# A change to a kernel

A Trainium2 kernel in raw Bass. Each change is traced through the code before it is run; then its result is given, and at the end why.

## The inputs

From the reference program:

~~~python
kernel_name = 'mk_metaformer_d2_conv_nchw256_r4_a5b920'
~~~

The reference program's inputs, by name, type and shape:

~~~text
x: float32 [16, 64, 56, 56]
L0_conv_w_l: float32 [1, 16, 3, 3, 3]
L0_conv_b_l: float32 [1]
L0_conv_w_r: float32 [1, 16, 3, 3, 3]
L0_conv_b_r: float32 [1]
L0_ffn_Wg: float32 [64, 8]
L0_ffn_bg: float32 [8]
L0_ffn_W1: float32 [8, 64, 256]
L0_ffn_b1: float32 [8, 256]
L0_ffn_W2: float32 [8, 256, 64]
L0_ffn_b2: float32 [8, 64]
L1_conv_weights: float32 [36864, 1]
L1_conv_real_scaling_factor: float32 [1, 64, 1, 1]
L1_ffn_Wr: float32 [64, 8]
L1_ffn_br: float32 [8]
L1_ffn_W1: float32 [8, 64, 128]
L1_ffn_b1: float32 [8, 128]
L1_ffn_W2: float32 [8, 128, 64]
L1_ffn_b2: float32 [8, 64]
L1_ffn_gamma: float32 [64]
L1_ffn_beta: float32 [64]
~~~

## The kernel

This version passes the check below. Parts that the changes do not touch are left out, as marked.

~~~python
from contextlib import ExitStack
import concourse.bass as bass
from concourse import mybir
F32 = mybir.dt.float32
F32R = mybir.dt.float32r
BF16 = mybir.dt.bfloat16
I32 = mybir.dt.int32
ALU = mybir.AluOpType
ACT = mybir.ActivationFunctionType
AX = mybir.AxisListType
P = 128
T, C, HH, WW = 16, 64, 56, 56
PIX = HH * WW
NP = T // 2
ROWS = 8
KT = HH // ROWS
NT = NP * KT
TW = ROWS * WW
SUB = 4
GW = TW // SUB
HALF = 16
# ... lines 22 to 29 left out
ST = 32
DT = NT - ST
CHUNK = 8
NCH = ST // CHUNK
CG = CHUNK * SUB * 2
NPR = E * (E - 1) // 2
BT = 256
NB = -(-((ST * TW * 2 + NPR * (BT - 1)) // BT) // 4) * 4
ROWW = C + 2
SUBW = 2 * ROWW + 2 * E
PWC = H0 + 2 * CH0 * C + 2 * CH0 + 1
ZF = NB * BT * ROWW // P // NT
# ... lines 42 to 44 left out
def build(nc, A, out):
    top = ExitStack()
    semaphores = []
    def sem(ctx, name):
        s = ctx.enter_context(nc.semaphore(name))
        semaphores.append(s)
        return s
    def sbuf(ctx, name, shape, dt=F32):
        return ctx.enter_context(nc.sbuf_tensor(name, shape, dt))
    def psum(ctx, name, shape, dt=F32):
# ... lines 55 to 61 stand in the diff
    WT = dram("scr_wtok", [DT, 2 * E, TW])
    ROWS_OF = dram("scr_rows", [ST, GW, SUB * SUBW])
    XS = dram("scr_sorted", [NB * BT, ROWW])
    YS = dram("scr_sorted_out", [NB * BT, C])
    PID = dram("scr_pair_of_block", [GW, 2], I32)
    XN4 = dram("scr_xn4", [NT, P, TW])
    IDX = dram("scr_idx", [NP, 4], I32)
    WSEL = dram("scr_wsel", [NP, 4])
# ... lines 70 to 74 left out
    def tile(x, n):
        return x[:, bass.ds(n, 1), :].rearrange("p o w -> p (o w)")
    def exists(n):
        return not isinstance(n, int) or 0 <= n < NT
    def rows(ap):
        return ap.rearrange("p (r w) -> p r w", w=WW)
    def wait(engine, s, value):
        if not isinstance(value, int) or value > 0:
            engine.wait_ge(s, value)
# ... lines 84 to 87 left out
    def every_tile(engine, step, unit, lag):
        for i in units(engine, NT // unit):
            for m in range(unit):
                step(unit * i + m, m)
        for m in range(lag):
            step(NT + m, m)
    class Norm:
        def __init__(self, ctx, tag, nx, nv, depth=2, group=0, xc=None, split=None):
# ... lines 96 to 99 left out
            if split:
                self.sq_hi = sbuf(ctx, tag + "_sq_hi", [P, depth, TW], F32R)
                self.sq_lo = sbuf(ctx, tag + "_sq_lo", [P, depth, TW], F32R)
                self.squared_hi, self.squared_lo = sem(ctx, tag + "_squared_hi"), sem(ctx, tag + "_squared_lo")
# ... lines 104 to 108 left out
            self.centred, self.squared, self.var_ready, self.seeded = (
                sem(ctx, tag + s) for s in ("_centred", "_squared", "_var_ready", "_seeded"))
            self.seed_squared, self.q_done, self.g_done, self.normed = (
                sem(ctx, tag + s) for s in ("_seed_squared", "_q_done", "_g_done", "_normed"))
# ... lines 113 to 118 left out
        def pe_centre(self, pe, n, m, x):
            b = self.at(m, self.nx)
            wait(pe, self.normed, self.freed(n, m, self.nx))
# ... lines 122 to 170 left out
        def dve_scale(self, dve, n, m, dst, accum=None, half_gamma=-0.5):
            dve.wait_ge(self.g_done, n + 1)
            xc, g = self.xc[:, self.at(m, self.nx), 0:TW], self.g[:, self.at(m, self.depth)]
            dve.scalar_tensor_tensor(out=dst, in0=xc, scalar=half_gamma, in1=g, op0=ALU.mult, op1=ALU.mult,
                                     accum_out=accum).then_inc(self.normed, 1)
        def dve_norm(self, dve, n, m, eps, dst, accum=None):
            self.dve_newton(dve, n, m, eps)
            self.dve_scale(dve, n, m, dst, accum)
    with top:
        moe0 = ExitStack()
        gates = ExitStack()
        pb = [sbuf(gates, f"gate_rows{h}", [4 * GM, HH + 2, WW]) for h in range(2)]
# ... lines 183 to 188 stand in the diff
            SW = TW // 4
            gw = sbuf(ctx, "gate_w", [P, 3, GS])
            xn = sbuf(ctx, "xn1", [P, 4, TW])
            gp = sbuf(ctx, "gate_part", [P, 2, 4, SW])
            gps = psum(ctx, "gate_psum", [P, 2, 512])
            ln = Norm(ctx, "ln1", 4, 2)
            zero = sbuf(ctx, "zero", [P, ZF])
            zero_set, cleared = sem(ctx, "p1_zero"), sem(ctx, "p1_cleared")
            consts, eps_set, x_in, added = (sem(ctx, "p1_" + s) for s in ("consts", "eps", "x", "added"))
            part_ready, part_copied = sem(ctx, "p1_part"), sem(ctx, "p1_part_copied")
            xn_stored = [sem(ctx, f"p1_xn_stored{b}") for b in range(4)]
            gp_stored = [sem(ctx, f"p1_gp_stored{b}") for b in range(2)]
            with nc.Block() as block:
                @block.sync
                def _(sp):
# ... lines 204 to 226 stand in the diff
                    sp.dma_start(gw[:], A["gate_w"]).then_inc(consts, 16)
# ... lines 228 to 242 stand in the diff
                        h, jj = divmod(j, 4)
                        sp.dma_start(pb[h][GM * jj:GM * (jj + 1), 1:HH + 1, :].rearrange("p (x r) w -> p x (r w)", r=2),
                                     GPART[KT * j:KT * (j + 1)].rearrange("k (q g) w -> g (k q) w", g=GS)[0:GM])\
                            .then_inc(loaded, 16)
                    sp.wait_ge(cleared, 16 * NT)
                    for b in range(4):
                        sp.wait_ge(xn_stored[b], 32 * NT // 4)
                    for b in range(2):
                        sp.wait_ge(gp_stored[b], 16 * NT // 8)
                @block.tensor
                def _(pe):
                    pe.wait_ge(consts, 48)
                    def gate(n, m):
                        pe.wait_ge(ln.normed, n + 1)
                        wait(pe, part_copied, n - 1)
                        for tap in (1, 0, 2):
                            to, fro = slice(max(0, 1 - tap), WW - max(0, tap - 1)), slice(max(0, tap - 1), WW - max(0, 1 - tap))
                            for q in range(4):
                                o = rows(gps[GS * q:GS * (q + 1), m % 2, 0:SW])
                                src = rows(xn[:, m % 4, SW * q:SW * (q + 1)])
                                mm = pe.matmul(o[:, :, to], gw[:, tap, :], src[:, :, fro], start=(tap == 1), stop=(tap == 2))
                        mm.then_inc(part_ready, 1)
                    def step(n, m):
                        if exists(n):
                            if isinstance(n, int):
                                pe.wait_ge(x_in, 16 if n == 0 else 32)
                            elif m == 0:
                                pe.wait_ge(x_in, 2 * n + 32)
                            ln.pe_centre(pe, n, m, tile(X, n))
                        if exists(n - 1):
                            ln.pe_var(pe, n - 1, m - 1)
                        if exists(n - 3):
                            gate(n - 3, m - 3)
                    every_tile(pe, step, UNIT, 3)
                @block.scalar
                def _(act):
                    act.wait_ge(eps_set, 2)
                    def copy_part(n, m):
                        act.wait_ge(part_ready, n + 1)
                        if m % 4 == 0:
                            wait(act, gp_stored[m // 4], 2 * (n - m))
                        act.activation(gp[:, m // 4, m % 4], gps[:, m % 2, 0:SW], ACT.Copy).then_inc(part_copied, 1)
                    def step(n, m):
                        if exists(n):
                            ln.act_square(act, n, m)
                        if exists(n - 1):
                            ln.act_seed(act, n - 1, m - 1, 0)
                        if exists(n - 4):
                            copy_part(n - 4, (m - 4) % UNIT)
                    every_tile(act, step, UNIT, 4)
                @block.vector
                def _(dve):
                    dve.memset(EPS[:, 0:1], EPS_C).then_inc(eps_set, 1)
                    dve.memset(EPS[:, 1:2], EPS_T).then_inc(eps_set, 1)
                    def step(n, m):
                        ln.dve_newton(dve, n, m, EPS_C)
                        wait(dve, xn_stored[m % 4], 8 * (n - m % 4))
                        wait(dve, part_ready, n - 3)
                        wait(dve, added, n - 3)
                        ln.dve_scale(dve, n, m, xn[:, m % 4])
                    every_tile(dve, step, UNIT, 0)
                @block.gpsimd
                def _(pool):
                    pool.memset(zero[:], 0.0).then_inc(zero_set, 1)
                    def step(n, m):
                        pool.wait_ge(ln.normed, n + 1)
                        x = tile(X, n)
                        pool.tensor_tensor(x, x, xn[:, m % 4], ALU.add).then_inc(added, 1)
# ... lines 311 to 330 stand in the diff
                            sp.dma_start(Z[KT:KT + NT].rearrange("(f h k) c w -> h k c f w", h=2, k=KT)[h, k],
                                         z[C * h:C * h + C, :, k, :]).then_inc(stored, 16)
                        sp.dma_start(Z[k], pair_rows(NP - 1)[:, k]).then_inc(stored, 16)
                        sp.dma_start(Z[KT + NT + k], pair_rows(0)[:, k]).then_inc(stored, 16)
                    sp.wait_ge(stored, 16 * 4 * KT)
                @block.gpsimd
                def _(pool):
                    pool.memset(gt[:], 0.0).then_inc(zeroed, 1)
                @block.vector
                def _(dve):
# ... lines 341 to 347 stand in the diff
                            dve.tensor_tensor(z[:, f, k], bps[:, f, 0:TW], z[:, f, k], ALU.mult).then_inc(gated, 1)
                @block.tensor
                def _(pe):
                    pe.wait_ge(loaded, 16 * (4 + NP))
                    pe.wait_ge(zeroed, 5)
                    def gate_sum(k):
# ... lines 354 to 362 left out
                    for k in range(KT):
# ... lines 364 to 366 left out
                        for f in range(4):
                            if k >= 1:
                                pe.wait_ge(gated, 4 * (k - 1) + f + 1)
                            pe.matmul(bps[:, f, 0:TW], gbc[:, f, :], gt[:, k % 2], start=True, stop=True).then_inc(spread, 1)
                @block.scalar
                def _(act):
                    act.wait_ge(zeroed, 5)
                    act.wait_ge(loaded, 16 * (4 + NP))
# ... lines 375 to 379 left out
        gates.close()
        LG = sbuf(moe0, "logits", [GW, DT * SUB * 2, E])
        pos = sbuf(moe0, "position", [GW, ST * SUB * 2], I32)
        pw = sbuf(moe0, "pair_weights", [GW, ST * SUB * 2, 2])
        hs = sbuf(moe0, "hidden", [P, 2 * CH0, 2, TW])
        onehot = hs[0:GW].rearrange("p k a w -> p (k a w)").bitcast(BF16)\
            .rearrange("p (c j g) -> p c j g", c=NCH, j=NPR)
        rank = sbuf(moe0, "rank", [GW, NCH, CG])
        ends = sbuf(moe0, "scan_ends", [GW, NCH, NPR])
# ... lines 389 to 403 stand in the diff
                at = ROWW * im + C
                pool.tensor_copy(rows_[:, :, at:at + 2],
                                 pw[:, 16 * j:16 * j + 16, :].rearrange("p (q i) v -> p q i v", i=2)[:, :, im])\
# ... lines 407 to 415 stand in the diff
            rg = sbuf(ctx, "rows_gate", [P, SUBW])
            bg = sbuf(ctx, "b_gate", [GW, SUB * 2, E])
            code_of = sbuf(ctx, "pair_code", [GW, NPR])
            xn = sbuf(ctx, "xn2", [P, 4, TW])
            raw = sbuf(ctx, "rows", [GW, 2, SUB, SUBW])
            lgs = sbuf(ctx, "sparse_logits", [GW, 2, CG, E])
# ... lines 422 to 446 left out
            ln = Norm(ctx, "ln2", 3, 2)
            consts, prepared, shifted, added, rows_ready, raw_done, lg_done, rank_done = (
                sem(ctx, "p3_" + s) for s in ("consts", "prepared", "shifted", "added", "rows_ready", "raw", "lg_done", "rank"))
            place_done, counted, thp_done, pid_out = (sem(ctx, "p3_" + s) for s in ("place", "counted", "tanh", "pid"))
            z_in = [sem(ctx, f"p3_z{b}") for b in range(2)]
            xn_stored = [sem(ctx, f"p3_xn_stored{b}") for b in range(4)]
            raw_stored = [sem(ctx, f"p3_raw_stored{b}") for b in range(2)]
# ... lines 454 to 463 left out
            with nc.Block() as block:
                @block.sync
                def _(sp):
                    def load(n, b):
                        def gated(tile_of, a, c0, c1):
                            return Z[tile_of:tile_of + 4, 2 * HALF * a + c0:2 * HALF * a + c1].rearrange("k c w -> c k w")
                        left, right = (0, HALF), (HALF, 2 * HALF)
                        sp.dma_start(win[C:P, b], Z[n + KT:n + KT + 4].rearrange("k c w -> c k w")).then_inc(z_in[b], 16)
                        sp.dma_start(win[0:HALF, b], gated(n + KT, 1, *left)).then_inc(z_in[b], 16)
                        sp.dma_start(win[HALF:2 * HALF, b], gated(n, 1, *right)).then_inc(z_in[b], 16)
                        sp.dma_start(win[2 * HALF:3 * HALF, b], gated(n + 2 * KT, 0, *left)).then_inc(z_in[b], 16)
                        sp.dma_start(win[3 * HALF:C, b], gated(n + KT, 0, *right)).then_inc(z_in[b], 16)
                    sp.dma_start(sel[:], A["shift_sel"]).then_inc(consts, 16)
                    sp.dma_start(rg[:], A["rows_gate"]).then_inc(consts, 16)
                    sp.dma_start(bg[:].rearrange("p s e -> p (s e)"), A["b_gate"].partition_broadcast(GW))\
                        .then_inc(consts, 16)
# ... lines 480 to 489 stand in the diff
                        if 0 <= n - 6 < ST:
                            sp.wait_ge(raw_done, 2 * (n - 6) + 2)
                            sp.dma_start(ROWS_OF[n - 6], raw[:, n % 2].rearrange("p s w -> p (s w)"))\
                                .then_inc(raw_stored[n % 2], 16)
                    for b in range(4):
                        sp.wait_ge(xn_stored[b], 16 * DT // 4)
                    for b in range(2):
                        sp.wait_ge(raw_stored[b], 16 * ST // 2)
                    sp.wait_ge(place_done, PLACE_STEPS)
                    sp.dma_start(PID, pidi[:]).then_inc(pid_out, 16)
                    sp.wait_ge(pid_out, 16)
                @block.gpsimd
                def _(pool):
# ... lines 503 to 515 stand in the diff
                    def shift(n):
                        if n % 4 == 0:
                            pe.wait_ge(z_in[n // 4 % 2], 80 * (n // 8 + 1))
                        pe.matmul(dps[:, 0:TW], sel[:], win[:, n // 4 % 2, n % 4], start=True, stop=True).then_inc(shifted, 1)
                    def count_rows():
                        pe.wait_ge(place_done, COUNT_STEPS)
# ... lines 522 to 529 left out
                    def rows_of(n):
                        pe.wait_ge(ln.normed, n + 1)
                        for h in range(2):
                            wait(pe, raw_done, 2 * n + h - 1)
                            for s in range(2):
                                cols = slice(GW * (2 * h + s), GW * (2 * h + s) + GW)
                                if n < ST:
                                    mm = pe.matmul(rows_half(h)[:, s], xn[:, n % 4, cols], rg[:], start=True, stop=True)
                                else:
                                    mm = pe.matmul(rows_half(h)[:, s, 2 * ROWW:], xn[:, n % 4, cols], rg[:, 2 * ROWW:],
# ... lines 540 to 542 left out
                    for n in range(NT + 4):
                        if 0 <= n - 2 < NT:
                            ln.pe_var(pe, n - 2, n - 2)
                        if n < NT:
                            pe.wait_ge(added, n + 1)
                            ln.pe_centre(pe, n, n, tile(X, n))
# ... lines 549 to 555 left out
                def _(act):
                    def copy_rows(n):
                        wait(act, lg_done, n - 1)
                        wait(act, raw_stored[n % 2], 16 * (min(n, ST) // 2))
                        for h in range(2):
                            act.wait_ge(rows_ready, 2 * n + h + 1)
                            if n < ST:
                                act.activation(raw[:, n % 2, 2 * h:2 * h + 2], rows_half(h), ACT.Copy).then_inc(raw_done, 1)
                            else:
                                act.activation(raw[:, n % 2, 2 * h:2 * h + 2, 2 * ROWW:], rows_half(h)[:, :, 2 * ROWW:],
                                               ACT.Copy).then_inc(raw_done, 1)
                    for n in range(NT + 5):
                        if 0 <= n - 1 < NT:
                            ln.act_square(act, n - 1, n - 1)
                        if 0 <= n - 2 < NT:
                            ln.act_seed(act, n - 2, n - 2, 1)
# ... lines 572 to 577 left out
                def _(dve):
# ... lines 579 to 583 left out
                    def keep_logits(n):
                        dve.wait_ge(raw_done, 2 * n + 2)
                        if n < ST:
                            k = n % CHUNK * SUB * 2
                            to = lgs[:, n // CHUNK % 2, k:k + SUB * 2, :]
                        else:
                            to = LG[:, (n - ST) * SUB * 2:(n - ST + 1) * SUB * 2, :]
                        dve.tensor_tensor(to.rearrange("p (s i) e -> p s (i e)", i=2), raw[:, n % 2, :, 2 * ROWW:],
                                          bg[:].rearrange("p (s i) e -> p s (i e)", i=2), ALU.add).then_inc(lg_done, 1)
                    def norm(n):
                        ln.dve_newton(dve, n, n, EPS_T)
                        wait(dve, rows_ready, 2 * (n - 3))
                        if n - 4 >= ST:
                            dve.wait_ge(xn_stored[n % 4], 16 * ((n - ST) // 4))
                        ln.dve_scale(dve, n, n, xn[:, n % 4])
# ... lines 599 to 644 left out
                    def place_step(s):
# ... lines 646 to 649 left out
                        c, t = divmod(s - BASED, 3)
                        k, v = divmod(s - PLACED, 2)
# ... lines 652 to 706 left out
                    for n in range(NT + 6):
                        if n < NT:
                            x = tile(X, n)
                            dve.wait_ge(shifted, n + 1)
                            dve.tensor_tensor(x, x, dps[:, 0:TW], ALU.add).then_inc(added, 1)
# ... lines 712 to 715 left out
                        c, k = divmod(n - CHUNK - 6, CHUNK)
# ... lines 717 to 723 left out
        G = 2 * SUB * 2
        w1 = sbuf(moe0, "w1", [P, E * H0])
        w2 = sbuf(moe0, "w2", [P, E, CH0, C])
        b1 = sbuf(moe0, "b1", [P, E, CH0])
        b2 = sbuf(moe0, "b2", [P, E])
        S = sbuf(moe0, "tokens", [P, 2, TW])
        WB = sbuf(moe0, "w_bc", [P, 2, E, TW])
        countdown = sbuf(moe0, "countdown", [GW, G, E])
        key = sbuf(moe0, "key", [GW, G, E])
        chosen = sbuf(moe0, "chosen", [GW, 2, G, E])
        rest = sbuf(moe0, "rest", [GW, G, E])
        best = sbuf(moe0, "best", [GW, 2, G])
        first = sbuf(moe0, "first", [GW, G])
        gap = sbuf(moe0, "gap", [GW, G])
        th = sbuf(moe0, "th", [GW, G])
        w12 = sbuf(moe0, "w12", [GW, 2, G])
        ident = sbuf(moe0, "ident", [P, P])
        wst = sbuf(moe0, "w_stage", [GW, 2, SUB, 32])
        wtt = sbuf(moe0, "w_strips", [P, 2, GW])
        wps = psum(moe0, "w_psum", [P, 2, 512])
        consts, prepared, top2_done, tanh_done, transposed, copied = (
            sem(moe0, "p4_" + s) for s in ("consts", "prepared", "top2", "tanh", "transposed", "copied"))
        tok_in = [sem(moe0, f"p4_tok{b}") for b in range(2)]
        wb_in = [sem(moe0, f"p4_wb{b}") for b in range(2)]
        wt_stored = [sem(moe0, f"p4_wt_stored{b}") for b in range(2)]
# ... lines 749 to 755 left out
        def load_tokens(sp, n, b):
            sp.dma_start(S[:, b], XN2[bass.ds(n, 1)].rearrange("o p w -> (o p) w")).then_inc(tok_in[b], 16)
        def load_weights(sp, n, b):
            for a in range(2):
                sp.dma_start(WB[C * a:C * a + C, b], WT[bass.ds(n, 1), E * a:E * a + E]
                             .rearrange("o e w -> (o e) w").partition_broadcast(C)).then_inc(wb_in[b], 16)
        def store_weights(sp, u):
            for b in range(2):
                sp.wait_ge(copied, 2 * u + b + 1)
                for s in range(SUB):
                    sp.dma_start(WT[bass.ds(2 * u + b, 1), :, GW * s:GW * (s + 1)]
# ... lines 767 to 777 left out
        def copy_weights(act, u):
            for b in range(2):
                act.wait_ge(transposed, 2 * u + 2)
                wait(act, wt_stored[b], 16 * SUB * u)
# ... lines 782 to 786 left out
        def top2_step(dve, u, s):
            L = LG[:, bass.ds(u * G, G), :]
# ... lines 789 to 819 left out
        with ExitStack() as ctx:
            pr = sbuf(ctx, "weighted", [P, 2, TW])
            wpb = sbuf(ctx, "block_weights", [P, 4, PWC])
            tkb = sbuf(ctx, "block_rows", [P, 4, 2, ROWW])
# ... lines 824 to 831 left out
            up_done, gelu_done, down_done, weighted, summed = (
                sem(ctx, "p4_" + s) for s in ("up", "gelu", "down", "weighted", "summed"))
            pid_in, turned, turned_in = (sem(ctx, "p4s_" + s) for s in ("pid", "turned", "turned_added"))
            turn, share_done, xs_done, b_up, b_gelu, b_down, ys_done, back, part_done, yo_done = (
                sem(ctx, "p4s_" + s) for s in ("turn", "share", "xs", "up", "gelu", "down", "ys", "back", "part", "yo"))
            wp_in = [sem(ctx, f"p4s_w{b}") for b in range(4)]
            tk_in = [sem(ctx, f"p4s_tok{b}") for b in range(4)]
            y_out = [sem(ctx, f"p4s_y{b}") for b in range(2)]
            got = [sem(ctx, f"p4s_got{b}") for b in range(4)]
            D1 = NU // 2
            ONE = SUB * SUBW
            flat = move[:].rearrange("p b t w -> p (b t w)")
            def gathered(k):
                return flat[:, (k % 4) * SUB * 2 * C:(k % 4 + 1) * SUB * 2 * C]
# ... lines 846 to 858 left out
            def every_block(engine, step):
                for i in range(2):
                    for m in range(4):
                        step(4 * i + m, m)
                with engine.Fori(2, NB // 4 - 2) as i:
                    for m in range(4):
                        step(4 * i + m, m)
                for m in range(8):
                    step(NB - 8 + m, m % 4)
                step(NB, 0)
            def turned_at(u, k, late):
                g, r = divmod(16 * (u - D1) + k - 3 - late, 3)
                return g if r == 0 and 0 <= g < ST - 1 else None
# ... lines 872 to 881 stand in the diff
                                       yo[:, n % 2].rearrange("p s c -> p (s c)")).then_inc(y_out[n % 2], 16)
                    for b in range(2):
                        pool.wait_ge(y_out[b], 16 * NB // 2)
                    for k in range(ST):
                        wait(pool, turned, k - 3)
                        for g in range(SUB * 2):
                            i = SUB * 2 * k + g
                            pool.indirect_dma_start(gathered(k)[:, C * g:C * g + C], None, YS,
                                                    bass.IndirectOffsetOnAxis(pos[:, i:i + 1], 0)).then_inc(got[k % 4], 16)
                @block.sync
                def _(sp):
                    def refill(u, b):
                        n = 2 * u + b
                        sp.wait_ge(wt_stored[b], 16 * SUB * (u + 2))
# ... lines 896 to 899 left out
                    def load_rows(n, b):
                        sp.dma_start(tkb[:, b].rearrange("p s w -> p (s w)"),
                                     XS.rearrange("(n p s) c -> n p (s c)", p=P, s=2)[bass.ds(n, 1)]
                                     .rearrange("o p w -> (o p) w")).then_inc(tk_in[b], 16)
                    def load_block(n, b):
                        pair = sp.value_load(pidr[0:1, bass.ds(n, 1)], min_val=0, max_val=NPR - 1)
                        sp.dma_start(wpb[:, b], A["pair_w"][bass.ds(pair, 1)].rearrange("o p w -> (o p) w"))\
                            .then_inc(wp_in[b], 16)
                    def step(n, m):
                        if isinstance(n, int) and n == NB:
                            return
                        if not isinstance(n, int) or n + 5 < NB:
                            sp.wait_ge(share_done, n + 2)
                            sp.wait_ge(turn, n + 2)
                            load_rows(n + 5, (m + 1) % 4)
                        if in_blocks(n + 3):
                            wait(sp, ys_done, n)
                            load_block(n + 3, (m + 3) % 4)
# ... lines 918 to 926 left out
                    for b in range(2):
                        sp.wait_ge(wt_stored[b], 16 * SUB)
                        load_weights(sp, b, b)
                    for u in units(sp, D1 - 1):
                        store_weights(sp, u + 1)
                        for b in range(2):
                            refill(u, b)
# ... lines 934 to 940 stand in the diff
                    load_rows(3, 3)
                    refill(D1 - 1, 1)
                    sp.wait_ge(share_done, 1)
                    sp.wait_ge(turn, 1)
                    load_rows(4, 0)
                    every_block(sp, step)
# ... lines 947 to 951 left out
                def _(pe):
# ... lines 953 to 974 left out
                    def turn_back(g):
                        pe.wait_ge(got[g % 4], 16 * SUB * 2 * (g // 4 + 1))
                        wait(pe, turned_in, g)
                        for s in range(SUB):
# ... lines 979 to 981 left out
                    def body(u, ahead=True, last=False):
                        for k in range(2 * E):
# ... lines 984 to 989 left out
                            elif ahead:
# ... lines 991 to 1026 left out
                    def step(n, m):
                        if in_blocks(n + 2):
                            tokens_wait(n + 2, m + 2)
                        for c in range(CH0):
                            if in_blocks(n + 1):
                                block_up(n + 1, m + 1, c)
                        if in_blocks(n + 2):
                            turn_tokens(n + 2, m + 2)
                        for c in range(CH0):
                            if in_blocks(n):
                                block_down(n, m, c)
                        if in_blocks(n - 1):
                            turn_out(n - 1, (m - 1) % 4)
# ... lines 1040 to 1044 left out
                    body(D1 - 1, ahead=False)
# ... lines 1046 to 1053 left out
                    every_block(pe, step)
# ... lines 1055 to 1057 left out
                    turn_back(ST - 1)
                @block.scalar
                def _(act):
                    def body(u, top2=True, ahead=True):
                        for k in range(4 * E):
                            e, c = divmod(k % SN, CH0)
# ... lines 1064 to 1067 left out
                            if k == 2 * CH0 + 1 and ahead:
# ... lines 1069 to 1082 left out
                    def step(n, m):
                        if in_blocks(n - 1):
                            block_out(n - 1, (m - 1) % 4)
                        for c in range(CH0):
                            if in_blocks(n + 1):
                                block_gelu(n + 1, m + 1, c)
# ... lines 1089 to 1095 left out
                    every_block(act, step)
# ... lines 1097 to 1099 left out
                def _(dve):
# ... lines 1101 to 1104 left out
                    def body(u, top2=True):
                        for k in range(2 * E):
                            b, e = divmod(k, E)
                            n = 2 * u + b
                            x = tile(X, ST + n)
# ... lines 1110 to 1141 left out
                    def step(n, m):
                        if in_blocks(n + 2):
                            keep_tokens(n + 2, m + 2)
                        if in_blocks(n - 1):
                            weigh_rows(n - 1, (m - 1) % 4)
# ... lines 1147 to 1157 left out
                    every_block(dve, step)
                    for u in range(D1, NU):
                        body(u, u + 2 < NU)
                    add_back(ST - 1)
        moe0.close()
        with ExitStack() as ctx:
# ... lines 1164 to 1174 left out
            consts, signed, zeroed, pad_hi_done, pad_lo_done, conv_done, x3_done = (
                sem(ctx, "p5_" + s) for s in ("consts", "signed", "zeroed", "pad_hi", "pad_lo", "conv", "x3"))
            average_ready = sem(ctx, "p5_average")
            stored = [sem(ctx, f"p5_stored{b}") for b in range(2)]
# ... lines 1179 to 1183 left out
            def every_step(engine, step):
                for i in units(engine, NP // 2 - 1):
                    for m in range(V):
                        step(V * i + m, m)
                for m in range(V):
                    step(NT - V + m, m)
            with nc.Block() as block:
                @block.sync
                def _(sp):
# ... lines 1193 to 1195 left out
                    def store(n, m):
                        sp.wait_ge(ln4.normed, n + 1)
                        sp.dma_start(XN4[bass.ds(n, 1)].rearrange("o p w -> (o p) w"), xn4[:, m % 2])\
# ... lines 1199 to 1203 left out
                def _(pe):
                    pe.wait_ge(average_ready, 1)
                    def conv(n, m):
                        pair, k = divmod(m, KT)
# ... lines 1208 to 1210 left out
                        for t9 in range(9):
                            dy, dx = divmod(t9, 3)
# ... lines 1213 to 1219 left out
                    def step(n, m):
                        if exists(n + LEAD):
                            ln3.pe_centre(pe, n + LEAD, m + LEAD, tile(X, n + LEAD))
                        conv(n, m)
                        if exists(n - 2):
                            ln4.pe_var(pe, n - 2, m)
                        if exists(n - 1):
                            centre4(n - 1, m + 1)
                        if exists(n + LEAD):
                            ln3.pe_var(pe, n + LEAD, m + LEAD)
# ... lines 1230 to 1236 left out
                    every_step(pe, step)
# ... lines 1238 to 1241 left out
                def _(act):
                    act.activation(AVGR[:], AVG[:], ACT.Copy).then_inc(average_ready, 1)
                    def step(n, m):
                        if exists(n + LEAD):
                            ln3.act_square(act, n + LEAD, m + LEAD)
                        if exists(n - 2):
                            ln4.act_seed(act, n - 2, m, 1)
                        if exists(n - 1):
                            ln4.act_square(act, n - 1, m + 1)
                        if exists(n + LEAD):
                            ln3.act_seed(act, n + LEAD, m + LEAD, 0)
# ... lines 1253 to 1259 left out
                    every_step(act, step)
# ... lines 1261 to 1264 left out
                def _(dve):
                    for border in borders(pad_hi):
                        dve.memset(border, 0.0).then_inc(zeroed, 1)
                    def norm3(n, m):
                        pair, k = divmod(m, KT)
                        wait(dve, pad_lo_done, n - 1)
                        ln3.dve_norm(dve, n, m, EPS_C, xn3[:, m % 2])
                        dve.wait_ge(ln3.normed, n + 1)
# ... lines 1273 to 1276 left out
                    def norm4(n, m):
                        wait(dve, stored[m % 2], past_stores(n, m))
                        ln4.dve_norm(dve, n, m, EPS_T, xn4[:, m % 2], accum=MSUM[:, bass.ds(n, 1)])
                    def past_stores(n, m):
                        return 8 * (n - m % 2)
                    def step(n, m):
                        if exists(n - 1) and exists(n + LEAD - 1):
                            norm3(n + LEAD - 1, (m + LEAD - 1) % V)
                        dve.wait_ge(conv_done, n + 1)
                        x = tile(X, n)
                        dve.scalar_tensor_tensor(out=x, in0=cps[:, m % 2, 0:TW], scalar=sf[:, 0:1], in1=x,
                                                 op0=ALU.mult, op1=ALU.add).then_inc(x3_done, 1)
                        if exists(n - 2):
                            norm4(n - 2, m)
# ... lines 1291 to 1293 left out
                    every_step(dve, step)
# ... lines 1295 to 1297 left out
                def _(pool):
                    for border in borders(pad_lo):
                        pool.memset(border, 0.0).then_inc(zeroed, 1)
                    def lo3(n, m):
                        pair, k = divmod(m, KT)
# ... lines 1303 to 1308 left out
                    def step(n, m):
                        if exists(n + LEAD):
                            ln3.pool_square_lo(pool, n + LEAD, m + LEAD)
                        if exists(n - 1) and exists(n + LEAD - 1):
                            lo3(n + LEAD - 1, (m + LEAD - 1) % V)
                        if exists(n - 1):
                            ln4.pool_square_lo(pool, n - 1, m + 1)
# ... lines 1316 to 1318 left out
                    every_step(pool, step)
                    ln4.pool_square_lo(pool, NT - 1, 1)
        with ExitStack() as ctx:
            wr = sbuf(ctx, "w_route", [P, E])
            br = sbuf(ctx, "b_route", [NP, 2, E])
            ones = sbuf(ctx, "ones8", [NP, NP])
            ms = sbuf(ctx, "mean", [P, NP])
            ms2 = sbuf(ctx, "mean_scaled", [P, NP])
            names = ("lg", "shift", "ex", "rw", "rs", "ex2", "rank", "beats", "tmp", "iota")
            t3 = {n: sbuf(ctx, "r_" + n, [NP, 2, E]) for n in names}
            mx, sm, ri = (sbuf(ctx, "r_" + n, [NP, 2]) for n in ("mx", "sm", "ri"))
            loads, scale = sbuf(ctx, "r_loads", [NP, E]), sbuf(ctx, "r_scale", [NP, E])
            pick = sbuf(ctx, "r_pick", [NP, 2, 2])
            pidx = sbuf(ctx, "r_pidx", [NP, 2, 2])
            pidi = sbuf(ctx, "r_pidi", [NP, 2, 2], I32)
            dd, ee, wse = (sbuf(ctx, "r_" + n, [NP, 2]) for n in ("dd", "ee", "wse"))
            wsel = sbuf(ctx, "r_wsel", [NP, 2, 2])
            lp = [psum(ctx, f"r_lg{a}", [NP, 512]) for a in range(2)]
            ldp = psum(ctx, "r_ldp", [NP, 512])
            consts, s_v, s_mm, s_a, s_out = (sem(ctx, "p6_" + s) for s in ("consts", "v", "mm", "a", "out"))
# ... lines 1339 to 1425 left out
        with ExitStack() as ctx:
# ... lines 1427 to 1451 left out
            (consts, idx_in, w2_sum, w2_mean, w2_done, b2_mm, b2_a, b2_done, up_done, gelu_done, down_done, u_done,
             squared, var_done, seeded, q_done, q2_done, g_done, normed, scaled, out_done) = (
                sem(ctx, "p7_" + s) for s in (
                    "consts", "idx", "w2sum", "w2mean", "w2", "b2mm", "b2a", "b2", "up", "gelu", "down", "u",
                    "squared", "var", "seeded", "q", "q2", "g", "normed", "scaled", "out"))
            w_in = [sem(ctx, f"p7_w{b}") for b in range(2)]
            tok_in = [[sem(ctx, f"p7_tok{b}_{k}") for k in range(KT)] for b in range(2)]
            stored = [sem(ctx, f"p7_stored{b}") for b in range(2)]
# ... lines 1460 to 1471 left out
            with nc.Block() as block:
                @block.sync
                def _(sp):
                    sp.dma_start(idr[:], IDX.rearrange("(o j) s -> o (j s)", o=1)).then_inc(idx_in, 16)
                    def load_weights(p, b):
                        for q in range(4):
# ... lines 1478 to 1485 left out
                            sp.dma_start(b2r[C * a:C * a + C, b, s:s + 1],
                                         A["b2_l1"][bass.ds(e, 1)].rearrange("o c u -> (o c) u")).then_inc(w_in[b], 16)
# ... lines 1488 to 1495 left out
                    def pair(p, b, last):
# ... lines 1497 to 1501 left out
                        for k in range(KT):
                            if not last:
                                if exists(p - 1):
                                    sp.wait_ge(normed, KT * (p - 1) + k + 1)
# ... lines 1506 to 1612 left out
                def _(dve):
# ... lines 1614 to 1643 left out
                    def finish(p, b, k):
                        n, v = KT * p + k, (KT * b + k) % 2
                        dve.wait_ge(g_done, n + 1)
                        dve.scalar_tensor_tensor(out=nrm[:, v], in0=u[:, b, k], scalar=hgam[:, 0:1], in1=g[:, v],
                                                 op0=ALU.mult, op1=ALU.mult).then_inc(normed, 1)
                        dve.wait_ge(normed, n + 1)
# ... lines 1650 to 1682 left out
        for im in range(2):
# ... lines 1684 to 1703 left out
    for im in range(2):
# ... lines 1705 to 1707 left out
    for im in range(2):
# ... lines 1709 to 1712 left out
    for im in range(2):
# ... lines 1714 to 1754 left out
~~~

## The check

Each version is built for the chip and then run in the instruction-level simulator with its race detector on. The run must end, and the outputs must be finite and agree with the reference within bounds. A version can fail by a data race, a semaphore race, a deadlock, NaN or inf, wrong values, a read of memory that it has not written, or a refusal by the build. The simulator fills memory that was never written with NaN and refuses most reads of bytes that still belong to an earlier tile.

## Change 1, to the kernel above

~~~diff
--- before.py
+++ after.py
@@ -55,7 +55,6 @@
         return ctx.enter_context(nc.psum_tensor(name, shape, dt))
     def dram(name, shape, dt=F32):
         return nc.dram_tensor(name, shape, dt).ap()
-    XLR = dram("scr_xlr", [NT, 4 * HALF, TW])
     GPART = dram("scr_gate_part", [NT, P, TW // 4])
     Z = dram("scr_gated", [NT + 2 * KT, 4 * HALF, TW])
     XN2 = dram("scr_xn2", [DT, P, TW])
@@ -183,6 +182,7 @@
         gs = sbuf(gates, "gate_sel", [4 * GM, 2, 3, 2 * T])
         gb = sbuf(gates, "gate_bias", [2 * T, 1])
         gbc = sbuf(gates, "gate_bc", [P, 4, P])
+        z = sbuf(gates, "gated", [P, 4, KT, TW])
         loaded = sem(gates, "gates_loaded")
         with ExitStack() as ctx:
             UNIT = 8
@@ -204,23 +204,25 @@
                     def load(n, tiles):
                         sp.dma_start(X[:, bass.ds(n, tiles), :], A["x"][bass.ds(n, tiles)].rearrange("k p w -> p k w"))\
                             .then_inc(x_in, 16)
-                    def step(n, m):
-                        if exists(n):
-                            sp.dma_start(XS.rearrange("(p q) c -> p (q c)", p=P)[:, bass.ds(n * ZF, ZF)], zero[:])\
+                    def step(n):
+                        if n < NT:
+                            sp.dma_start(XS.rearrange("(p q) c -> p (q c)", p=P)[:, ZF * n:ZF * (n + 1)], zero[:])\
                                 .then_inc(cleared, 16)
-                        if m == 0 and exists(n) and exists(n - UNIT):
+                        if n % UNIT == 0 and UNIT <= n < NT:
                             sp.wait_ge(x_in, 2 * n + 16)
                             load(n, UNIT)
-                        if exists(n - UNIT):
-                            sp.wait_ge(ln.normed, n - UNIT + 1)
+                        d = n - UNIT
+                        if d >= 0:
+                            j, k = divmod(d, KT)
+                            sp.wait_ge(ln.normed, d + 1)
                             for a in range(2):
-                                sp.dma_start(XLR[bass.ds(n - UNIT, 1), 2 * HALF * a:2 * HALF * (a + 1)]
-                                             .rearrange("o c w -> (o c) w"),
-                                             xn[C * a:C * a + 2 * HALF, m % 4]).then_inc(xn_stored[m % 4], 16)
-                        if m % 4 == 3 and exists(n - UNIT):
-                            sp.wait_ge(part_copied, n - UNIT + 1)
-                            sp.dma_start(GPART[bass.ds(n - UNIT - 3, 4)].rearrange("n p w -> p n w"), gp[:, m // 4])\
-                                .then_inc(gp_stored[m // 4], 16)
+                                to = C * (j % 2) + 2 * HALF * a
+                                sp.dma_start(z[to:to + 2 * HALF, j // 2, k], xn[C * a:C * a + 2 * HALF, d % 4])\
+                                    .then_inc(xn_stored[d % 4], 16)
+                            if d % 4 == 3:
+                                sp.wait_ge(part_copied, d + 1)
+                                sp.dma_start(GPART[d - 3:d + 1].rearrange("n p w -> p n w"), gp[:, d // 4 % 2])\
+                                    .then_inc(gp_stored[d // 4 % 2], 16)
                     sp.dma_start(CEN[:], A["centre"]).then_inc(consts, 16)
                     load(0, 1)
                     sp.dma_start(AVG[:], A["average"]).then_inc(consts, 16)
@@ -228,15 +230,16 @@
                     sp.wait_ge(x_in, 16)
                     load(1, UNIT - 1)
                     sp.wait_ge(zero_set, 1)
-                    every_tile(sp, step, UNIT, 0)
+                    for n in range(NT):
+                        step(n)
                     sp.dma_start(gs[:], A["gate_sel"]).then_inc(loaded, 16)
                     sp.dma_start(gbc[:], A["gate_bc"]).then_inc(loaded, 16)
                     sp.dma_start(gb[0:T, :], A["b_l"].partition_broadcast(T)).then_inc(loaded, 16)
                     sp.dma_start(gb[T:2 * T, :], A["b_r"].partition_broadcast(T)).then_inc(loaded, 16)
                     for j in range(NP):
                         if j == NP - 2:
-                            for m in range(UNIT):
-                                step(NT + m, m)
+                            for n in range(NT, NT + UNIT):
+                                step(n)
                         groups = KT * (j + 1) // 4 + 1 if j < NP - 2 else NT // 4
                         for b in range(2):
                             sp.wait_ge(gp_stored[b], 16 * ((groups + 1 - b) // 2))
@@ -311,20 +314,15 @@
                     every_tile(pool, step, UNIT, 0)
         with ExitStack() as ctx:
             gt = sbuf(ctx, "gates", [P, 2, TW])
-            z = sbuf(ctx, "gated", [P, 4, KT, TW])
             gps = psum(ctx, "gate_sum", [2 * T, 2, 512])
             bps = psum(ctx, "gate_bc_psum", [P, 4, 512])
             zeroed, summed, tanhed, spread, gated, stored = (
                 sem(ctx, "p2_" + s) for s in ("zeroed", "summed", "tanhed", "spread", "gated", "stored"))
-            z_in = sem(ctx, "p2_z_in")
             with nc.Block() as block:
                 def pair_rows(j):
                     return z[C * (j % 2):C * (j % 2) + C, j // 2]
                 @block.sync
                 def _(sp):
-                    for j in range(NP):
-                        sp.dma_start(pair_rows(j), XLR[KT * j:KT * (j + 1)].rearrange("k c w -> c k w"))\
-                            .then_inc(z_in, 16)
                     for k in range(KT):
                         sp.wait_ge(gated, 4 * (k + 1))
                         for h in range(2):
@@ -341,7 +339,6 @@
                     for h in range(2):
                         for r in (0, HH + 1):
                             dve.memset(pb[h][:, r, :], 0.0).then_inc(zeroed, 1)
-                    dve.wait_ge(z_in, 16 * NP)
                     for k in range(KT):
                         for f in range(4):
                             dve.wait_ge(spread, 4 * k + f + 1)
@@ -389,15 +386,15 @@
         gaps = sbuf(moe0, "pair_gap", [GW, NCH * CG])
         lower = sbuf(moe0, "first_is_lower", [GW, NCH * CG])
         move = sbuf(moe0, "moved_rows", [GW, 2, 2, SUB * SUBW])
-        sent, fixed = sem(moe0, "p4s_sent"), sem(moe0, "p4s_fixed")
+        sent, fixed = [sem(moe0, f"p4s_sent{b}") for b in range(2)], sem(moe0, "p4s_fixed")
         rows_in = [sem(moe0, f"p4s_rows{b}") for b in range(2)]
         NJ = ST // 2
         EARLY = 2
         def fetch(pool, j):
-            wait(pool, sent, 16 * 2 * SUB * 2 * (j - 1))
+            wait(pool, sent[j % 2], 16 * 16 * (j // 2))
             pool.dma_start(move[:, j % 2], ROWS_OF[2 * j:2 * j + 2].rearrange("t p w -> p t w"))\
                 .then_inc(rows_in[j % 2], 16)
-        def send(pool, j):
+        def send(pool, j, ahead):
             pool.wait_ge(rows_in[j % 2], 16 * (j // 2 + 1))
             rows_ = move[:, j % 2].rearrange("p t (s w) -> p (t s) w", w=SUBW)
             for im in range(2):
@@ -407,9 +404,11 @@
                     .then_inc(fixed, 1)
             pool.wait_ge(fixed, 2 * j + 2)
             for g in range(16):
+                if g == 8 and j + 1 < NJ:
+                    ahead(j + 1)
                 sub, im = divmod(g, 2)
                 pool.indirect_dma_start(XS, bass.IndirectOffsetOnAxis(pos[:, 16 * j + g:16 * j + g + 1], 0),
-                                        rows_[:, sub, ROWW * im:ROWW * im + ROWW], None).then_inc(sent, 16)
+                                        rows_[:, sub, ROWW * im:ROWW * im + ROWW], None).then_inc(sent[j % 2], 16)
         with ExitStack() as ctx:
             win = sbuf(ctx, "shifted_and_own", [P, 2, 4, TW])
             sel = sbuf(ctx, "shift_sel", [P, P])
@@ -480,10 +479,12 @@
                     sp.dma_start(code_of[:], A["pair_code"].partition_broadcast(GW)).then_inc(consts, 16)
                     sp.dma_start(before[:], A["before"]).then_inc(consts, 16)
                     sp.dma_start(lane[:], A["lane"]).then_inc(consts, 16)
+                    load(0, 0)
                     for n in range(NT + 6):
-                        if n % 4 == 0 and n < NT:
-                            wait(sp, added, n - 4)
-                            load(n, n // 4 % 2)
+                        g = n + 3
+                        if g % 4 == 0 and g < NT:
+                            wait(sp, shifted, g - 4)
+                            load(g, g // 4 % 2)
                         if ST <= n - 5 < NT:
                             sp.wait_ge(ln.normed, n - 4)
                             sp.dma_start(XN2[n - 5 - ST], xn[:, (n - 5) % 4]).then_inc(xn_stored[(n - 5) % 4], 16)
@@ -503,13 +504,13 @@
                     def stored_rows(j):
                         for b in range(2):
                             pool.wait_ge(raw_stored[b], 16 * (j + 1))
-                    stored_rows(0)
-                    fetch(pool, 0)
+                    def fetch_stored(j):
+                        stored_rows(j)
+                        fetch(pool, j)
+                    fetch_stored(0)
                     for j in range(EARLY):
-                        stored_rows(j + 1)
-                        fetch(pool, j + 1)
                         pool.wait_ge(place_done, BASED + 3 * (2 * j // CHUNK) + 3)
-                        send(pool, j)
+                        send(pool, j, fetch_stored)
                 @block.tensor
                 def _(pe):
                     pe.wait_ge(consts, 96)
@@ -872,10 +873,10 @@
             with nc.Block() as block:
                 @block.gpsimd
                 def _(pool):
+                    def fetch_next(j):
+                        fetch(pool, j)
                     for j in range(EARLY, NJ):
-                        if j + 1 < NJ:
-                            fetch(pool, j + 1)
-                        send(pool, j)
+                        send(pool, j, fetch_next)
                     for n in range(NB):
                         pool.wait_ge(yo_done, 2 * n + 2)
                         pool.dma_start(YS.rearrange("(n p s) c -> n p (s c)", p=P, s=2)[n],
@@ -934,7 +935,8 @@
                     store_weights(sp, D1)
                     refill(D1 - 1, 0)
                     sp.wait_ge(pid_in, 16)
-                    sp.wait_ge(sent, 16 * ST * SUB * 2)
+                    for b in range(2):
+                        sp.wait_ge(sent[b], 16 * 16 * NJ // 2)
                     for n in range(3):
                         load_rows(n, n)
                         load_block(n, n)
~~~

### Trace

1. Hunks in order.
 - Scratch `XLR` removed.
 - `z`, [P,4,KT,TW], moves from the phase 2 context to `gates`, so it is live in phase 1.
 - The phase 1 sync `step` becomes a static loop. It stores `xn` straight to `z`, and `GPART` is written from `gp[:, d // 4 % 2]`. Semaphores: `cleared`, `x_in`, `xn_stored`, `gp_stored`.
 - The late steps inside the `pb` loop are renamed.
 - Phase 2 loses `z_in`, its loads and the vector wait.
 - `sent` becomes two semaphores. `fetch` and `send` change, and the fetch ahead now sits at `g == 8`.
 - Phase 3 loads `win` three iterations earlier and waits on `shifted` instead of `added`.
 - Pool loops in phases 3 and 4 pass a fetch function. The phase 4 sync waits on both `sent` semaphores.

2. Space in phase 1. NT is 56 and TW is 448, so X takes 56\*1792 = 100352 bytes per partition. z takes 28\*1792 = 50176, and the two `pb` take 2\*58\*56\*4 = 25984. `xn` is 7168, `gp` 3584, `gw` with GS 32 is 384, `gs` 768, `gbc` 2048. `onehot` covers all of `hs`, and E = 8 gives NB = 140 and ZF = 330, so `zero` is 1320. Three 128-column constants would be 1536. The sum is 193320. The Trainium skill's SBUF page gives about 208 KiB usable, or 212992 bytes, so about 19672 remain for `Norm`. Its `xc` is sliced `0:TW`, as a 512-wide PSUM bank would be: 4 + 2 + 2 for `gate_psum` makes exactly 8 banks. The other Norm buffers at depth 2 cost 3584 each. Five (square, seed, seed squared, q, g) take 17920 and end near 211240; a sixth would not fit. The allocation lines of `Norm` are left out, so the total stays open, with a plausible fit and a thin margin.

3. Coverage of `z`. For d = 0: j = 0, k = 0, and a = 0,1 give `to` = 0 and 32, from `xn` partitions 0:32 and 64:96. For d = 7: j = 1, k = 0, `to` = 64 and 96, column group 0. For d = 55: j = 7, k = 6, `to` = 64 and 96, group 3. All eight pairs fill both 64-partition halves of four groups and seven k. The removed path put `2 * HALF * a` rows of XLR at the same place in `pair_rows(j)`. Shapes agree, [32,448] to [32,448], both SBUF, with partitions in dim 0. The bytes land where phase 2 reads.

4. Are all those writes complete before phase 2 reads without `z_in`? Each d adds 32 to `xn_stored[d % 4]`, 14 tiles per slot, so 448. The closing lines wait for `32 * NT // 4` = 448 on each of four slots before the sync engine leaves the block. Full counts mean the data landed. Phase 2's multiply `z[:, f, k]` runs in the next block. Closed by the four waits.

5. Slot reuse in phase 1. Vector waits `8 * (n - m % 4)`: for n = 4 it is 32, both stores of tile 0; for n = 9 it is 64, tiles 1 and 5 on slot 1; for n = 55 it is 8\*52 = 416, the 13 earlier tiles. `xn[..., d % 4]` equals the old `m % 4`, since UNIT is 8. For `gp`, d = 3 uses half 0, d = 7 half 1, d = 55 gives 13 % 2 = 1. `copy_part` at tile 8 waits 16 on half 0, which is the d = 3 store. The final counts are 7\*16 = 112 = `16 * NT // 8`.

6. Could the static loop starve a load? At n = 8 it waits x_in 32, supplied by load(0,1) and load(1,7), then loads 8 to 15. PE at tile 8 waits 48. At n = 48 it waits 112, which the earlier loads give. Normed waits at n ask for tile n - 8, whose X is already loaded. The main loop ends at d = 47 with 12 GPART groups. For j = 5, `groups` is 42//4+1 = 11, which is met; at j = 6 the steps 56 to 63 store d = 48 to 55. No wait here precedes its supplier.

7. Phase 2 otherwise. `zeroed` still reaches 1 + 4 = 5, and `gated` and `stored` are untouched. No printed use of `XLR` or `z_in` is left.

8. `win` reuse. load(0,0) comes first; n = 1 gives g = 4, no wait, slot 1; n = 5 gives g = 8, waits shifted 4, slot 0; n = 49 gives g = 52, waits 48, slot 1. Matmul 3 is the last reader of slot 0, and its completion makes shifted 4. The printed reader of `win` is only `shift`; the vector add reads `dps` and X, so `added` is not needed for this buffer. PE waits `80 * (n // 8 + 1)`: shifted 4 implies z_in[0] had reached 80 before the next five increments are issued, so no mixed count arises.

9. Does the earlier wait close a cycle? At iteration n the sync engine needs shift of tile n - 2, having issued raw stores through n - 7 and XN2 stores through n - 6. Row copies near tile n - 6 need the raw store of about tile n - 8, already issued. Norm of a tile near n - 5 needs the store of n - 9. Some order lines of PE and vector are left out, but several tiles of slack remain.

10. `sent`. j = 0 and 1 wait nothing. j = 2 waits sent[0] at 256, the 16 DMAs of send(0). j = 3 waits sent[1] at 256. j = 15 waits 256\*7 = 1792, the seven sends 1 to 13. When fetch(j) waits, send(j-1) has issued only on the other parity, so no other increment can fill the count. `move[:, j % 2]` is free of its readers when refilled. `rows_in` has waits at 16\*(j//2+1), one DMA per step.

11. The hand-over. fetch_stored(0) requires raw_stored 16 each (tiles 0, 1). Inside send(0), fetch(1) waits 32; inside send(1), fetch(2) waits 48, tiles 4 and 5. Phase 4 begins with send(2), whose rows were fetched in send(1), and send(2) fetches 3. send(15) fetches nothing. No other engine's section in phase 3 waits for the Pool sends, so the mid-send wait blocks none of those sections.

12. Final totals: eight sends per parity, 2048 each, and `16 * 16 * NJ // 2` = 2048. Both are awaited before XS is read. The later gathers into `move` follow `yo_done`, which comes from blocks loaded after this wait, so the last sends are ordered before them too.

13. Weighing. The riskiest new access is phase 2's read and rewrite of `z`, closed by the `xn_stored` waits at 448. The split `sent` and the earlier `win` load close by count. What remains is the unseen size of `Norm` against a nearly full SBUF in phase 1, where a build refusal would come first. The forecast is a pass with that reservation.

Verdict before the run: it passes the check (chance of passing: 84 in 100).

### Result

The version passed the check. It also gave the right result on a Trainium2 chip.

## Why change 1 passed

A near version failed with a semaphore race:

~~~text
SemaphoreRace: Pool (I-1801) waits for semaphore $129 p4s_sent >= 256, which can be met by Pool (I-1747) (incremented it to 144), Pool (I-1750) (incremented it to 160), Pool (I-1753) (incremented it to 176), Pool (I-1756) (incremented it to 192), Pool (I-1759) (incremented it to 208), Pool (I-1762) (incremented it to 224), Pool (I-1765) (incremented it to 240), Pool (I-1768) (incremented it to 256) and also by Pool (I-1776) (incremented it to 272), Pool (I-1779) (incremented it to 288), Pool (I-1782) (incremented it to 304), Pool (I-1785) (incremented it to 320), Pool (I-1788) (incremented it to 336), Pool (I-1791) (incremented it to 352), Pool (I-1794) (incremented it to 368), Pool (I-1797) [cut]
~~~

From that version to this one:

~~~diff
--- before.py
+++ after.py
@@ -387,10 +387,10 @@
         lower = sbuf(moe0, "first_is_lower", [GW, NCH * CG])
         move = sbuf(moe0, "moved_rows", [GW, 2, 2, SUB * SUBW])
-        sent, fixed = sem(moe0, "p4s_sent"), sem(moe0, "p4s_fixed")
+        sent, fixed = [sem(moe0, f"p4s_sent{b}") for b in range(2)], sem(moe0, "p4s_fixed")
         rows_in = [sem(moe0, f"p4s_rows{b}") for b in range(2)]
         NJ = ST // 2
         EARLY = 2
         def fetch(pool, j):
-            wait(pool, sent, 16 * 2 * SUB * 2 * (j - 1))
+            wait(pool, sent[j % 2], 16 * 16 * (j // 2))
             pool.dma_start(move[:, j % 2], ROWS_OF[2 * j:2 * j + 2].rearrange("t p w -> p t w"))\
                 .then_inc(rows_in[j % 2], 16)
@@ -409,5 +409,5 @@
                 sub, im = divmod(g, 2)
                 pool.indirect_dma_start(XS, bass.IndirectOffsetOnAxis(pos[:, 16 * j + g:16 * j + g + 1], 0),
-                                        rows_[:, sub, ROWW * im:ROWW * im + ROWW], None).then_inc(sent, 16)
+                                        rows_[:, sub, ROWW * im:ROWW * im + ROWW], None).then_inc(sent[j % 2], 16)
         with ExitStack() as ctx:
             win = sbuf(ctx, "shifted_and_own", [P, 2, 4, TW])
@@ -936,5 +936,6 @@
                     refill(D1 - 1, 0)
                     sp.wait_ge(pid_in, 16)
-                    sp.wait_ge(sent, 16 * ST * SUB * 2)
+                    for b in range(2):
+                        sp.wait_ge(sent[b], 16 * 16 * NJ // 2)
                     for n in range(3):
                         load_rows(n, n)
~~~

The delicate place is `fetch(j+1)`, now called at `g == 8` inside `send(j)`, after eight scatters of `send(j)` have been issued. It refills the half of `move` that `send(j-1)` reads.

In the near version every scatter incremented the one `sent`. `fetch(2)`, inside `send(1)`, waited for 256. The message lists the increments to 144 through 256, which fit the last eight of `send(0)`, and those from 272 up, which fit the first eight of `send(1)`. The instruction ids are matched to these sends by count, so that pairing is likely. The later scatters could fill the count while a read of the old rows was still in flight.

The kernel before the change also had one `sent`. It called `fetch(pool, j + 1)` before `send(pool, j)`, so the awaited value was the sum of everything issued.

The passing version keeps the mid-send fetch and counts on `sent[j % 2]`. `fetch(2)` waits `sent[0]` >= 256, exactly the 16 scatters of `send(0)`. `send(1)` increments only `sent[1]`, and `send(2)` comes after the wait. At the last fetch, j = 15, the value is 1792, the seven odd sends 1 to 13.

The deciding rule is behind the message: a wait must not be met by an increment that it did not count, unless that increment is ordered after the wait or after the increments that the wait counted. The Trainium skill's DMA page gives the same hazard for two DMAs in flight on one semaphore.

The trace in hindsight. Step 10 decided it: it found that at `fetch(j)` the half-issued `send(j-1)` counts only on the other parity, so no other increment can fill the count. Step 12 closed the totals at 2048 per parity. Step 13 ranked the access to `z` as riskiest, while the near run shows the split `sent` to be the tested danger; step 10 had closed it. Step 2 rested on left-out `Norm` lines and guessed five buffers; the pass settles that the allocation fits, without confirming that guess. Step 9 leaned on left-out order lines; the pass settles that no deadlock occurs. Steps 3 to 6 and 8 recount correctly.

To carry over. When a DMA prefetch with its wait is moved into the middle of a batch of DMAs, check whether the batch's already issued increments can fill the awaited count, and whether each buffer half counts on its own semaphore.
